# A change to a kernel

A Trainium2 kernel in raw Bass. Each change is traced through the code before it is run; then its result is given, and at the end why.

## The inputs

From the reference program:

~~~python
kernel_name = 'mk_prb_d1_jaxref_r8_6e9a6e'
~~~

The reference program's inputs, by name, type and shape:

~~~text
L0_attn_x: float32 [16, 256, 256]
L0_attn_wq: float32 [256, 256]
L0_attn_wk: float32 [256, 256]
L0_attn_wv: float32 [256, 256]
L0_attn_wo: float32 [256, 256]
L0_attn_fq1_w: float32 [16, 16]
L0_attn_fq1_b: float32 [16]
L0_attn_fq2_w: float32 [16, 16]
L0_attn_fq2_b: float32 [16]
L0_attn_fk1_w: float32 [16, 16]
L0_attn_fk1_b: float32 [16]
L0_attn_fk2_w: float32 [16, 16]
L0_attn_fk2_b: float32 [16]
L0_attn_norm_w: float32 [16]
L0_ffn_router_w: float32 [8, 256]
L0_ffn_gate_w: float32 [8, 512, 256]
L0_ffn_up_w: float32 [8, 512, 256]
L0_ffn_down_w: float32 [8, 256, 512]
~~~

## The kernel

This version passes the check below. Parts that the changes do not touch are left out, as marked.

~~~python
from contextlib import ExitStack
import concourse.bass as bass
from concourse import mybir
from concourse.alu_op_type import AluOpType as ALU
F32 = mybir.dt.float32
F32R = mybir.dt.float32r
BF16 = mybir.dt.bfloat16
I32 = mybir.dt.int32
U32 = mybir.dt.uint32
ACT = mybir.ActivationFunctionType
X_AXIS = mybir.AxisListType.X
P = 128
NT = 4096
D = 256
KC = D // P
BLK = 512
NBLK = NT // BLK
TT = BLK // P
DK = 16
HH = P // DK
PAIRS = HH // 2
NE = 8
# ... lines 23 to 27 left out
AUG = D + NE
FT = 256
SUB = FT // P
MAX_TILES = NT // FT
WE = KC * NI * 2 + IC * D
# ... lines 33 to 38 stand in the diff
        self.eng, self.sem, self.base, self.n = eng, sem, base, 0
    def link(self, ins):
# ... lines 41 to 47 stand in the diff
            return ctx.enter_context(nc.sbuf_tensor(name, shape, dt))
        def ps(name, shape, dt=F32):
            return ctx.enter_context(nc.psum_tensor(name, shape, dt))
# ... lines 51 to 56 left out
        ident = sb("ident", [P, P])
        head_mask = sb("head_mask", [P, HH, DK])
        head_mean = sb("head_mean", [P, P])
        causal = sb("causal", [P, P])
        before = sb("before", [P, P], BF16)
        ones_bf = sb("ones_bf", [P, P], BF16)
# ... lines 63 to 65 left out
        lower_e = sb("lower_e", [P, NE, NE])
        parity = sb("parity", [P, 2])
        parity_b = sb("parity_b", [P, 2])
        eps = sb("eps", [P, 1])
        bq2 = sb("bq2", [P, 1])
# ... lines 71 to 81 stand in the diff
        w_lo = [sb(f"w_lo{i}", [P, WE], F32R) for i in range(2)]
        base = sb("base", [P, TT + 1, NE])
        from_end = sb("from_end", [P, TT])
        tile_no = sb("tile_no", [P, TT])
        idx_acc = sb("idx_acc", [P, NE, 2, NT // P])
# ... lines 87 to 89 left out
        def sb1(name, shape, dt=F32):
            return ph1.enter_context(nc.sbuf_tensor(name, shape, dt))
# ... lines 92 to 98 left out
        ln_o = sb1("ln_o", [P, 2, BLK])
        slot_i = sb1("slot_i", [P, TT, NE], I32)
        lo_i = sb1("lo_i", [P, TT, NE], I32)
        xna = sb1("xna", [P, TT, AUG])
        xT_hi = sb1("xT_hi", [P, KC, BLK], F32R)
        xT_lo = sb1("xT_lo", [P, KC, BLK], F32R)
        t2q = sb1("t2q", [P, 2, BLK])
        t2k = sb1("t2k", [P, 2, 2, BLK])
        q = sb1("q", [P, 2, BLK])
        kz = sb1("kz", [P, 2, 2, BLK])
        kf = sb1("kf", [P, 2, 2, P])
# ... lines 110 to 116 stand in the diff
        on_hi = sb1("on_hi", [P, 2, BLK], F32R)
        on_lo = sb1("on_lo", [P, 2, BLK], F32R)
        xr = sb1("xr", [P, TT, D])
        yout = sb1("yout", [P, TT, D])
        lg = sb1("lg", [P, TT, NE])
# ... lines 122 to 130 left out
        sel = sb1("sel", [P, TT, NE], BF16)
# ... lines 132 to 135 left out
        oh_hi = sb1("oh_hi", [P, TT * NE, NT // P])
        oh_rhs = sb1("oh_rhs", [P, TT * NE, 2, NT // P], BF16)
# ... lines 138 to 146 left out
        gT_hi = sb2("gT_hi", [P, KC, FT], F32R)
        gT_lo = sb2("gT_lo", [P, KC, FT], F32R)
        sg = sb2("sg", [P, IC, FT])
        h = sb2("h", [P, IC, FT])
        h_hi = sb2("h_hi", [P, IC, FT], F32R)
# ... lines 152 to 162 stand in the diff
                 "gi_step gathered xg_free ghi_ok glo_ok gu_ps silu_ok h_free hhi_ok hlo_ok y_ps ya_ok yd_ok "
# ... lines 164 to 177 stand in the diff
        block = ctx.enter_context(nc.Block())
        @block.sync
# ... lines 180 to 188 stand in the diff
                if not last:
                    sp.wait_ge(xn_ok, s + 1)
                    sp.dma_start(xa[:, :, :], x_blk[s + 1]).then_inc(x_in, DMA)
                sp.wait_ge(o_free, 2 * s + 2)
                sp.dma_start(xr[:, :, :], x_blk[s]).then_inc(xr_in, DMA)
                sp.wait_ge(w_ok, s + 1)
                sp.dma_start(table_blk[s], xna[:, :, :]).then_inc(table_in, DMA)
                sp.wait_ge(y_ok, 2 * s + 2)
                sp.dma_start(out_blk[s], yout[:, :, :]).then_inc(yout_free, DMA)
# ... lines 198 to 200 left out
            for e in range(1, NE):
                sp.wait_ge(wsplit, PIECES * e)
                sp.dma_start(w_raw[:, :], wffn[e]).then_inc(w_in, DMA)
        @block.gpsimd
        def _(pool):
            g = nc.gpsimd
            g.memset(ident[:, :], 0.0).then_inc(pool_step, 1)
            g.memset(head_mask[:, :, :], 1.0).then_inc(pool_step, 1)
            g.memset(causal[:, :], 1.0).then_inc(pool_step, 1)
            g.memset(before[:, :], 1.0).then_inc(pool_step, 1)
            g.memset(lower_e[:, :, :], 1.0).then_inc(pool_step, 1)
            pool.wait_ge(pool_step, 5)
# ... lines 213 to 216 left out
            g.affine_select(out=causal[:, :], in_=causal[:, :], compare_op=ALU.is_ge, fill=0.0,
                            base=0, pattern=[[1, P]], channel_multiplier=-1).then_inc(pool_step, 1)
            g.affine_select(out=before[:, :], in_=before[:, :], compare_op=ALU.is_ge, fill=0.0,
                            base=-1, pattern=[[1, P]], channel_multiplier=-1).then_inc(pool_step, 1)
            g.affine_select(out=lower_e[:, :, :], in_=lower_e[:, :, :], compare_op=ALU.is_ge, fill=0.0,
                            base=-1, pattern=[[1, NE], [-1, NE]], channel_multiplier=0).then_inc(pool_step, 1)
            pool.wait_ge(pool_step, 10)
            g.affine_select(out=head_mask[:, :, :], in_=head_mask[:, :, :], compare_op=ALU.is_ge, fill=0.0,
                            base=DK - 1, pattern=[[DK, HH], [0, DK]], channel_multiplier=-1).then_inc(pool_step, 1)
            pool.wait_ge(pool_step, 11)
# ... lines 227 to 238 left out
            g.memset(vz[:, :, :, :, :], 0.0)
            g.memset(yout[:, :, :], 0.0).then_inc(yout_free, DMA)
            g.tensor_scalar(head_mean[:, :], head_mask[:, :, :].rearrange("p h d -> p (h d)"), 1.0 / DK, None,
# ... lines 242 to 254 stand in the diff
                for t in range(TT):
                    last = g.tensor_scalar(oh_rhs[:, t * NE:(t + 1) * NE, 1, :], oh_hi[:, t * NE:(t + 1) * NE, :],
                                           tile_no[:, t:t + 1], None, ALU.mult)
                last.then_inc(oh_ok, 1)
                pool.wait_ge(oh_ok, s + 1)
                pool.sem_inc(pool_gate, 1)
                chain.link(g.tensor_scalar(tile_no[:, :], tile_no[:, :], float(TT), None, ALU.add))
                for half in range(2):
# ... lines 263 to 272 stand in the diff
                wlo = w_lo[par][:, bass.ds(c0, PW)]
                link(g.tensor_copy(whi, raw))
                g.tensor_tensor(wlo, raw, whi.bitcast(F32), ALU.subtract).then_inc(wsplit, 1)
            step = pool.alloc_register("pool_steps")
            pool.reg_mov(step, b_reg)
            def link(ins):
                ins.then_inc(pool_step, 1)
                pool.wait_ge(pool_step, pool.snap(step) + 1)
                pool.reg_add(step, step, 1)
                pool.sem_inc(pool_gate, 1)
            pool.wait_ge(w_in, DMA)
# ... lines 284 to 286 left out
            pool.wait_ge(table_in, DMA * NBLK)
            pool.wait_ge(yout_free, DMA * (NBLK + 1))
# ... lines 289 to 322 left out
            with pool.Fori(0, NE // 2) as ep:
                for par in range(2):
# ... lines 325 to 343 left out
                    for piece in range(1, PIECES):
                        with pool.If(n + PIECES - pool.snap(pieces) < piece + 1):
                            pool.wait_ge(w_free, ep * 2 + (par + 1))
                            pool.wait_ge(w_in, (ep * 2 + (par + 2)) * DMA)
# ... lines 348 to 354 left out
            pool.wait_ge(scattered, (pool.snap(done) + 1) * (SUB * DMA))
        @block.scalar
        def _(act):
            a = nc.scalar
            for f in range(4):
                act.wait_ge(fused_ps, f + 1)
                a.activation(wqk_hi[:, f, :, :].rearrange("p c n -> p (c n)"), A[f][:, :], ACT.Copy).then_inc(setup_act, 1)
            def token_rstd(s):
                act.wait_ge(var_ok, s + 1)
                a.activation(ln_x[:, :], var_eps[:, :], ACT.Ln).then_inc(ln_x_ok, 1)
                act.wait_ge(ln_x_ok, s + 1)
# ... lines 366 to 411 stand in the diff
            done = act.alloc_register("act_tiles")
            act.reg_mov(done, 0)
            def tokens_hi(n):
                act.wait_ge(xg_free, n + 2)
                a.activation(gT_hi[:, :, :].rearrange("p c t -> p (c t)"), A[0][:, :], ACT.Copy).then_inc(ghi_ok, 1)
            tokens_hi(0)
            with act.Fori(0, NE // 2) as ep:
                for par in range(2):
                    n = act.value_load(n_tiles[0:1, bass.ds(ep * 2 + par, 1)], min_val=1, max_val=MAX_TILES)
                    with act.Fori(0, n):
                        t = act.snap(done, min_val=0, max_val=NE * MAX_TILES - 1)
                        for ic in range(IC):
# ... lines 424 to 426 left out
                            a.activation(h_hi[:, ic, :], h[:, ic, :], ACT.Copy).then_inc(hhi_ok, 1)
                        tokens_hi(t + 1)
                        act.wait_ge(y_ps, t * SUB + 1)
                        act.wait_ge(scattered, (t + 3) * (SUB * DMA))
                        a.activation(ybuf[:, 0, :], O[0][:, 0:D], ACT.Copy,
                                     scale=w_tok[:, bass.ds(t * (SUB * NE) + (ep * 2 + par), 1)]).then_inc(ya_ok, 1)
                        act.reg_add(done, done, 1)
        @block.vector
        def _(dve):
            v = nc.vector
            c0 = Chain(dve, setup_dve)
            dve.wait_ge(loads, 3 * DMA)
            dve.wait_ge(masks, 1)
            for f in range(4):
                v.tensor_tensor(feat[:, f, :].rearrange("p (h d) -> p h d", h=HH), head_mask[:, :, :],
                                smalls[:, f * DK:(f + 1) * DK].unsqueeze(1).to_broadcast([P, HH, DK]),
                                ALU.mult).then_inc(feat_ok, 1)
            for par in range(2):
                last = v.tensor_reduce(parity[:, par:par + 1], head_mask[:, par:HH:2, 0:1].rearrange("p h d -> p d h"),
                                       axis=X_AXIS, op=ALU.add)
            c0.link(last)
# ... lines 448 to 460 stand in the diff
                                       wqk_hi[:, f, :, :].rearrange("p c n -> p (c n)").bitcast(F32), ALU.subtract)
                last.then_inc(fused_ok, 1)
            v.memset(mx[:, :], 0.0).then_inc(o_free, 2)
            chain_reg = dve.alloc_register("dve_base")
            dve.reg_mov(chain_reg, 0)
            def norm_stats(s, chain):
                dve.wait_ge(x_in, DMA * s + DMA)
                for t in range(TT):
                    last = v.bn_stats(stats[:, t, :], xa[:, t, :])
                chain.link(last)
                dve.sem_inc(dve_gate, 1)
                for t in range(TT):
                    last = v.bn_aggr(mv[:, t, :], stats[:, t, :])
                chain.link(last)
                v.tensor_scalar(var_eps[:, :], mv[:, :, 1], LN_EPS, None, ALU.add).then_inc(var_ok, 1)
# ... lines 476 to 481 left out
            def norm_apply(s, first=False):
                if not first:
                    dve.wait_ge(table_in, DMA * s)
                    dve.wait_ge(xt_ps, KC * s)
                for t in range(TT):
                    last = v.tensor_scalar(xna[:, t, 0:D], xa[:, t, :], mv[:, t, 0:1], rstd_x[:, t:t + 1],
                                           ALU.subtract, ALU.mult)
                last.then_inc(xn_ok, 1)
# ... lines 490 to 499 stand in the diff
                v.tensor_tensor(ls[:, :, :], lg[:, :, :], mx[:, :].unsqueeze(2).to_broadcast([P, TT, NE]),
                                ALU.subtract).then_inc(ls_ok, 1)
            def softmax_tail(s, chain):
                dve.wait_ge(ex_ok, s + 1)
                chain.link(v.tensor_reduce(sm[:, :], ex[:, :, :], axis=X_AXIS, op=ALU.add))
# ... lines 505 to 516 left out
            def choose(s, chain):
                chain.link(v.tensor_reduce(cum[:, :, :], c_gt[:, :, :, :], axis=X_AXIS, op=ALU.add))
                chain.link(v.tensor_scalar(keep[:, :, :], cum[:, :, :], TOP_P, None, ALU.is_le))
                v.tensor_copy(sel[:, :, :], keep[:, :, :]).then_inc(sel_ok, 1)
                v.tensor_tensor(xna[:, :, D:AUG], pr[:, :, :], keep[:, :, :], ALU.mult).then_inc(w_ok, 1)
            def slots(s, chain):
# ... lines 523 to 526 left out
                v.tensor_tensor(slot[:, :, :], A[2][:, 0:TT * NE].rearrange("p (t e) -> p t e", t=TT),
                                base[:, 0:TT, :], ALU.add).then_inc(rank_ok, 1)
# ... lines 529 to 539 left out
                v.tensor_tensor(oh_hi[:, :, :], hi_iota[:, :].unsqueeze(1).to_broadcast([P, n, NT // P]),
                                hi.unsqueeze(2).to_broadcast([P, n, NT // P]), ALU.is_equal).then_inc(slot_ok, 1)
                v.tensor_scalar(from_end[:, :], from_end[:, :], float(-BLK), None, ALU.add)
                chain.link(v.tensor_copy(base[:, 0, :], base[:, TT, :]))
            def one_hot(s, t):
                ins = v.tensor_tensor(oh_lo[:, t * NE:(t + 1) * NE, :], lo_iota[:, :].unsqueeze(1).to_broadcast([P, NE, P]),
                                      slot_lo[:, t, :].unsqueeze(2).to_broadcast([P, NE, P]), ALU.is_equal)
                if t == TT - 1:
                    ins.then_inc(lo_ok, 1)
            def head_norm(s, half, chain):
                dve.wait_ge(ro_ok, 2 * s + half + 1)
# ... lines 551 to 593 stand in the diff
                v.tensor_tensor(idx_acc[:, :, :, :].rearrange("p e a n -> p (e a n)"),
                                A[3][:, :], idx_acc[:, :, :, :].rearrange("p e a n -> p (e a n)"),
# ... lines 596 to 609 stand in the diff
            chain = Chain(dve, dve_step, None)
            norm_stats(0, chain)
# ... lines 612 to 618 stand in the diff
            block_step(NBLK - 1, True)
            chain = Chain(dve, dve_step, dve.snap(chain_reg))
            dve.wait_ge(idx_ok, NBLK)
            dve.wait_ge(table_in, DMA * NBLK)
            dve.wait_ge(yout_free, DMA * (NBLK + 1))
# ... lines 624 to 637 left out
            def tokens_lo(n):
                dve.wait_ge(ghi_ok, n + 1)
                v.tensor_tensor(gT_lo[:, :, :].rearrange("p c t -> p (c t)"), A[0][:, :],
                                gT_hi[:, :, :].rearrange("p c t -> p (c t)").bitcast(F32), ALU.subtract).then_inc(glo_ok, 1)
# ... lines 642 to 644 left out
            with dve.Fori(0, NE // 2) as ep:
                for par in range(2):
                    n = dve.value_load(n_tiles[0:1, bass.ds(ep * 2 + par, 1)], min_val=1, max_val=MAX_TILES)
                    with dve.Fori(0, n):
                        t = dve.snap(done, min_val=0, max_val=NE * MAX_TILES - 1)
                        for ic in range(IC):
# ... lines 651 to 653 left out
                            v.tensor_tensor(h_lo[:, ic, :], h[:, ic, :], h_hi[:, ic, :].bitcast(F32),
                                            ALU.subtract).then_inc(hlo_ok, 1)
                        tokens_lo(t + 1)
                        dve.wait_ge(y_ps, t * SUB + 2)
                        dve.wait_ge(scattered, (t + 3) * (SUB * DMA))
                        v.tensor_scalar(ybuf[:, 1, :], O[1][:, 0:D],
                                        w_tok[:, bass.ds(t * (SUB * NE) + (NE + par) + ep * 2, 1)], None,
                                        ALU.mult).then_inc(yd_ok, 1)
                        dve.reg_add(done, done, 1)
        @block.tensor
        def _(pe):
            mm = nc.tensor.matmul
            def product(out_ap, l_hi, l_lo, r_hi, r_lo, n, k):
                mm(out_ap, l_hi, r_hi, start=(k == 0), stop=False)
                mm(out_ap, l_hi, r_lo, start=False, stop=False)
                return mm(out_ap, l_lo, r_hi, start=False, stop=(k == n - 1))
            pe.wait_ge(natural, DMA)
            for f in range(4):
                pe.wait_ge(feat_ok, f + 1)
                for kc in range(KC):
                    for hc in range(2):
                        last = mm(A[f][:, kc * D + hc * P:kc * D + hc * P + P], nat[:, f // 2, hc, kc * P:(kc + 1) * P],
                                  feat[:, f, :], start=True, stop=True)
                last.then_inc(fused_ps, 1)
# ... lines 678 to 706 stand in the diff
                    pe.wait_ge(qk_ok, 6 * s + 3 * half + 3)
                rows = slice(32 * g, 32 * g + 32)
                for t in range(2):
# ... lines 710 to 722 stand in the diff
                    tok = slice((2 * b + 1) * P, (2 * b + 2) * P)
                    mm(O[half][:, tok], kv[:, half, b, :], q[:, half, tok], start=True, stop=True, skip_group_check=True)
                pe.wait_ge(s_ok, NGROUP * s + i + 1)
                for t in range(2):
# ... lines 727 to 790 stand in the diff
                    for t in range(TT):
                        n = t * NE + e
# ... lines 793 to 811 stand in the diff
            pe.nop().then_inc(xg_free, 1)
            pe.nop().then_inc(w_free, 1)
            pe.wait_ge(tab_ok, 1)
            pe.wait_ge(o_free, 2 * NBLK + 2)
            done = pe.alloc_register("pe_tiles")
            pe.reg_mov(done, 0)
            def tokens(n):
                pe.wait_ge(gathered, n * (SUB * DMA) + SUB * DMA)
# ... lines 820 to 826 left out
            with pe.Fori(0, NE // 2) as ep:
                for par in range(2):
# ... lines 829 to 831 left out
                    with pe.Fori(0, n):
# ... lines 833 to 845 left out
                        for ic in range(IC):
                            pe.wait_ge(hlo_ok, t * IC + (ic + 1))
                            w = slice(down0 + ic * D, down0 + (ic + 1) * D)
                            for sub in range(SUB):
                                tok = slice(sub * P, (sub + 1) * P)
# ... lines 851 to 855 left out
                    pe.wait_ge(y_ps, pe.snap(done) * SUB)
                    pe.nop().then_inc(w_free, 1)
def kernel(**inputs):
# ... lines 859 to 862 left out
    by_row = lambda w: w.reshape(KC, P, -1).transpose(1, 0, 2)
    heads = lambda v: np.tile(v, (HH, 1))
    arrays = {
        "x": a["x"].reshape(NT, D),
# ... lines 867 to 874 stand in the diff
    }
    arrays = {n: np.ascontiguousarray(v) for n, v in arrays.items()}
    nc = bacc.Bacc("TRN2", target_bir_lowering=False, num_devices=1)
# ... lines 878 to 880 left out
    build(nc, out=out, **args)
    r = run_bass_kernel_spmd(nc, [arrays], core_ids=[0])
    return r.results[0]["out"].reshape(inputs["L0_attn_x"].shape)
~~~

## The check

Each version is built for the chip and then run in the instruction-level simulator with its race detector on. The run must end, and the outputs must be finite and agree with the reference within bounds. A version can fail by a data race, a semaphore race, a deadlock, NaN or inf, wrong values, a read of memory that it has not written, or a refusal by the build. The simulator fills memory that was never written with NaN and refuses most reads of bytes that still belong to an earlier tile. The race detector takes semaphore waits and drains, with what follows from them, as order. Queue order serves between TensorE's matmuls and transposes, except in the row-tile case below; on another engine it does not order a compute instruction's write after an earlier compute instruction's read, whatever the distance. It also counts as data races, when nothing orders them, two engines on one PSUM bank and 32-partition quadrant, reads included; two matmuls from different row tiles of one tiling mode into one bank and quadrant; and two Pool instructions in which different Q7 cores both read or both write the same 16 partitions, the cores being counted from each operand's start partition. A wait on an engine's compute instruction covers its earlier compute instructions. Most reads of SBUF or PSUM bytes last written under another tensor's name are refused, padding included.

## Change 1, to the kernel above

~~~diff
--- before.py
+++ after.py
@@ -33,6 +33,7 @@
 PIECES = 4
 PW = WE // PIECES
 NGROUP = 2 * 2 * PAIRS
+NS = 4
 DMA = 16
 class Chain:
     def __init__(self, eng, sem, base=None):
@@ -41,7 +42,7 @@
         ins.then_inc(self.sem, 1)
         self.n += 1
         self.eng.wait_ge(self.sem, self.n if self.base is None else self.base + self.n)
-def build(nc, x, wqk_nat, small, wvo, router, wffn, out):
+def build(nc, x, wqk_nat, small, wvr, wo, wffn, out):
     ctx = ExitStack()
     with ctx:
         def sb(name, shape, dt=F32):
@@ -71,11 +72,10 @@
         smalls = sb("smalls", [P, 4 * DK + 5])
         wqk_hi = sb("wqk_hi", [P, 4, KC, D], F32R)
         wqk_lo = sb("wqk_lo", [P, 4, KC, D], F32R)
-        wvo_hi = sb("wvo_hi", [P, 2, KC, D], F32R)
-        wvo_lo = sb("wvo_lo", [P, 2, KC, D], F32R)
-        rt_raw = sb("rt_raw", [P, KC, NE])
-        rt_hi = sb("rt_hi", [P, KC, NE], F32R)
-        rt_lo = sb("rt_lo", [P, KC, NE], F32R)
+        wvr_hi = sb("wvr_hi", [P, KC, AUG], F32R)
+        wvr_lo = sb("wvr_lo", [P, KC, AUG], F32R)
+        wo_hi = sb("wo_hi", [P, KC, D], F32R)
+        wo_lo = sb("wo_lo", [P, KC, D], F32R)
         feat = sb("feat", [P, 4, P])
         w_raw = sb("w_raw", [P, WE])
         w_hi = [sb(f"w_hi{i}", [P, WE], F32R) for i in range(2)]
@@ -110,7 +110,7 @@
         k_tok = sb1("k_tok", [P, 2, 2, P])
         kv = sb1("kv", [P, 2, 2, P])
         vz = sb1("vz", [P, TT, 2 * PAIRS, 4, DK])
-        s_sb = sb1("s_sb", [P, 2, 4, P])
+        s_sb = sb1("s_sb", [P, NS, 4, P])
         sq = sb1("sq", [P, 2, BLK])
         rstd_o = sb1("rstd_o", [P, 2, BLK])
         on = sb1("on", [P, 2, BLK])
@@ -152,11 +152,14 @@
         h_lo = sb2("h_lo", [P, IC, FT], F32R)
         ybuf = sb2("ybuf", [P, SUB, D])
         w_tok = sb2("w_tok", [P, (NE * MAX_TILES + 1) * SUB * NE])
-        A = [ps(f"A{i}", [P, 512]) for i in range(4)]
+        A_all = ps("A_all", [P, 4, 512])
+        A = [A_all[:, i, :] for i in range(4)]
         S = [ps(f"S{i}", [P, 512]) for i in range(2)]
+        scores_banks = S + A[0:2]
+        values_banks = [A[2], A[3], A[0], A[1]]
         O = [ps(f"O{i}", [P, 512]) for i in range(2)]
         names = ("loads natural masks feat_ok fused_ps fused_ok split_ok setup_dve setup_act "
-                 "x_in xn_ok xt_ps xhi_ok xlo_ok lg_ps lg_ok proj_ps t2_ok qk_ok v_ok kf_ok kt_ps kt_ok kv_ps kv_ok "
+                 "x_in xn_ok xt_ps xhi_ok xlo_ok lg_ok proj_ps t2_ok qk_ok v_ps v_ok kf_ok kt_ps kt_ok kv_ps kv_ok "
                  "s_ps s_ok pv_ps sq_ok ms_ps ro_ok var_ok rs0_ok ln_x_ok ln_o_ok on_ok onhi_ok onlo_ok wo_ps o_free xr_in yout_free y_ok "
                  "ls_ok ex_ok sel_ok rank_ps rank_ok slot_ok lo_ok oh_ok idx_ps idx_ok w_ok table_in "
                  "dve_step pool_step act_step tab_ok w_in wsplit w_free "
@@ -164,14 +167,15 @@
                  "wt_ok scattered pool_gate dve_gate pe_gate")
         sems = {n: sem(n) for n in names.split()}
         (loads, natural, masks, feat_ok, fused_ps, fused_ok, split_ok, setup_dve, setup_act,
-         x_in, xn_ok, xt_ps, xhi_ok, xlo_ok, lg_ps, lg_ok, proj_ps, t2_ok, qk_ok, v_ok, kf_ok, kt_ps, kt_ok, kv_ps, kv_ok,
+         x_in, xn_ok, xt_ps, xhi_ok, xlo_ok, lg_ok, proj_ps, t2_ok, qk_ok, v_ps, v_ok, kf_ok, kt_ps, kt_ok, kv_ps, kv_ok,
          s_ps, s_ok, pv_ps, sq_ok, ms_ps, ro_ok, var_ok, rs0_ok, ln_x_ok, ln_o_ok, on_ok, onhi_ok, onlo_ok, wo_ps, o_free, xr_in, yout_free, y_ok,
          ls_ok, ex_ok, sel_ok, rank_ps, rank_ok, slot_ok, lo_ok, oh_ok, idx_ps, idx_ok, w_ok, table_in,
          dve_step, pool_step, act_step, tab_ok, w_in, wsplit, w_free,
          gi_step, gathered, xg_free, ghi_ok, glo_ok, gu_ps, silu_ok, h_free, hhi_ok, hlo_ok, y_ps, ya_ok, yd_ok,
          wt_ok, scattered, pool_gate, dve_gate, pe_gate) = [sems[n] for n in names.split()]
         nat = w_raw[:, 0:2 * KC * D].rearrange("p (m c k) -> p m c k", m=2, c=KC)
-        vo_raw = w_raw[:, 2 * KC * D:4 * KC * D].rearrange("p (m c k) -> p m c k", m=2, c=KC)
+        wvr_raw = w_raw[:, 2 * KC * D:2 * KC * D + KC * AUG].rearrange("p (c k) -> p c k", c=KC)
+        wo_raw = w_raw[:, 2 * KC * D + KC * AUG:3 * KC * D + KC * AUG].rearrange("p (c k) -> p c k", c=KC)
         down0 = 2 * KC * NI
         def bank_gu(ic):
             return (A[1], A[2], A[3], S[0])[ic]
@@ -180,9 +184,9 @@
         def _(sp):
             sp.dma_start(xa[:, :, :], x_blk[0]).then_inc(x_in, DMA)
             sp.dma_start(smalls[:, :], small).then_inc(loads, DMA)
-            sp.dma_start(rt_raw[:, :, :], router).then_inc(loads, DMA)
             sp.dma_start(nat, wqk_nat).then_inc(natural, DMA)
-            sp.dma_start(vo_raw, wvo).then_inc(loads, DMA)
+            sp.dma_start(wvr_raw, wvr).then_inc(loads, DMA)
+            sp.dma_start(wo_raw, wo).then_inc(loads, DMA)
             sp.wait_ge(split_ok, 2)
             sp.dma_start(w_raw[:, :], wffn[0]).then_inc(w_in, DMA)
             def block_step(s, last):
@@ -242,13 +246,14 @@
                             ALU.mult).then_inc(masks, 1)
             b_reg = pool.alloc_register("pool_base")
             pool.reg_mov(b_reg, 11)
-            def block_step(s):
-                chain = Chain(pool, pool_step, pool.snap(b_reg))
+            def first_keys(s):
                 for half in range(2):
                     pool.wait_ge(qk_ok, 6 * s + 3 * half + 3)
                     first = [kz[:, half, par, :].rearrange("p (b c m) -> p b c m", b=2, c=2)[:, :, 0, :]
                              for par in range(2)]
                     g.tensor_tensor(kf[:, half, :, :], first[0], first[1], ALU.add).then_inc(kf_ok, 1)
+            def block_step(s, last):
+                chain = Chain(pool, pool_step, pool.snap(b_reg))
                 pool.wait_ge(slot_ok, s + 1)
                 pool.sem_inc(pool_gate, 1)
                 g.tensor_scalar(oh_rhs[:, :, 0, :], oh_hi[:, :, :], part[:, 0:1], None, ALU.mult)
@@ -263,10 +268,13 @@
                     pool.wait_ge(onhi_ok, 2 * s + half + 1)
                     g.tensor_tensor(on_lo[:, half, :], on[:, half, :], on_hi[:, half, :].bitcast(F32),
                                     ALU.subtract).then_inc(onlo_ok, 1)
+                if not last:
+                    first_keys(s + 1)
                 pool.reg_add(b_reg, b_reg, chain.n)
+            first_keys(0)
             with pool.Fori(0, NBLK - 1) as s:
-                block_step(s)
-            block_step(NBLK - 1)
+                block_step(s, False)
+            block_step(NBLK - 1, True)
             def split_piece(par, c0):
                 raw = w_raw[:, bass.ds(c0, PW)]
                 whi = w_hi[par][:, bass.ds(c0, PW)]
@@ -366,46 +374,51 @@
                 a.activation(rstd_x[:, :], ln_x[:, :], ACT.Exp, scale=-0.5).then_inc(rs0_ok, 1)
             def head_rstd(s, half):
                 act.wait_ge(ms_ps, 2 * s + half + 1)
-                a.activation(ln_o[:, half, :], (A[0] if half == 0 else A[2])[:, :], ACT.Ln, bias=eps[:, 0:1]).then_inc(ln_o_ok, 1)
+                a.activation(ln_o[:, half, :], A[3 - half][:, :], ACT.Ln, bias=eps[:, 0:1]).then_inc(ln_o_ok, 1)
                 act.wait_ge(ln_o_ok, 2 * s + half + 1)
                 a.activation(rstd_o[:, half, :], ln_o[:, half, :], ACT.Exp, scale=-0.5).then_inc(ro_ok, 1)
+            def heads_hi(s, half):
+                act.wait_ge(on_ok, 2 * s + half + 1)
+                a.activation(on_hi[:, half, :], on[:, half, :], ACT.Copy).then_inc(onhi_ok, 1)
             def front(s):
                 for c in range(KC):
                     act.wait_ge(xt_ps, KC * s + c + 1)
-                    a.activation(xT_hi[:, c, :], A[c][:, :], ACT.Copy).then_inc(xhi_ok, 1)
-            def block_step(s, last):
+                    a.activation(xT_hi[:, c, :], S[c][:, :], ACT.Copy).then_inc(xhi_ok, 1)
+            def second_maps(s):
                 for half in range(2):
-                    act.wait_ge(proj_ps, 6 * s + 2 * half + 1)
-                    if not last or True:
-                        a.activation(t2q[:, half, :], A[1][:, :], ACT.Identity, bias=bq2[:, 0:1],
-                                     scale=DK ** -0.5).then_inc(t2_ok, 1)
-                    act.wait_ge(proj_ps, 6 * s + 2 * half + 2)
+                    act.wait_ge(proj_ps, 4 * s + 2 * half + 1)
+                    a.activation(t2q[:, half, :], A[1][:, :], ACT.Identity, bias=bq2[:, 0:1],
+                                 scale=DK ** -0.5).then_inc(t2_ok, 1)
+                    act.wait_ge(proj_ps, 4 * s + 2 * half + 2)
                     for par in range(2):
                         a.activation(t2k[:, half, par, :], A[3][:, :], ACT.Identity, bias=parity_b[:, par:par + 1],
                                      scale=parity[:, par:par + 1]).then_inc(t2_ok, 1)
-                for i in range(2):
-                    act.wait_ge(proj_ps, 6 * s + 5 + i)
-                    for j in range(2):
-                        o = vz[:, 2 * i + j, :, 0:4:3, :]
-                        last_v = a.activation(o, A[i][:, j * D:(j + 1) * D].rearrange("p (g e d) -> p g e d", e=2, d=DK),
-                                              ACT.Copy)
-                    last_v.then_inc(v_ok, 1)
+            def block_step(s, last):
+                for t in range(TT):
+                    act.wait_ge(v_ps, TT * s + t + 1)
+                    a.activation(vz[:, t, :, 0:4:3, :], values_banks[t][:, 0:D].rearrange("p (g e d) -> p g e d", e=2, d=DK),
+                                 ACT.Copy).then_inc(v_ok, 1)
                 act.wait_ge(kt_ps, s + 1)
                 a.activation(k_tok[:, :, :, :].rearrange("p a b m -> p (a b m)"), A[2][:, :], ACT.Copy).then_inc(kt_ok, 1)
                 act.wait_ge(ls_ok, s + 1)
                 a.activation(ex[:, :, :], ls[:, :, :], ACT.Exp).then_inc(ex_ok, 1)
-                for half in range(2):
-                    act.wait_ge(pv_ps, NGROUP * s + NGROUP // 2 * (half + 1))
-                    a.activation(sq[:, half, :], O[half][:, :], ACT.Square).then_inc(sq_ok, 1)
-                    if half == 1 and not last:
-                        front(s + 1)
-                    head_rstd(s, half)
-                    act.wait_ge(on_ok, 2 * s + half + 1)
-                    a.activation(on_hi[:, half, :], on[:, half, :], ACT.Copy).then_inc(onhi_ok, 1)
-                    if half == 0 and not last:
-                        token_rstd(s + 1)
+                if not last:
+                    token_rstd(s + 1)
+                act.wait_ge(pv_ps, NGROUP * s + NGROUP // 2)
+                a.activation(sq[:, 0, :], O[0][:, :], ACT.Square).then_inc(sq_ok, 1)
+                head_rstd(s, 0)
+                heads_hi(s, 0)
+                if not last:
+                    front(s + 1)
+                act.wait_ge(pv_ps, NGROUP * s + NGROUP)
+                a.activation(sq[:, 1, :], O[1][:, :], ACT.Square).then_inc(sq_ok, 1)
+                head_rstd(s, 1)
+                heads_hi(s, 1)
+                if not last:
+                    second_maps(s + 1)
             token_rstd(0)
             front(0)
+            second_maps(0)
             with act.Fori(0, NBLK - 1) as s:
                 block_step(s, False)
             block_step(NBLK - 1, True)
@@ -448,13 +461,13 @@
             v.tensor_scalar(parity_b[:, :], parity[:, :], smalls[:, 4 * DK + 3:4 * DK + 4], None, ALU.mult)
             v.tensor_scalar(bq2[:, :], smalls[:, 4 * DK + 1:4 * DK + 2], DK ** -0.5, None, ALU.mult)
             for c in range(KC):
-                last = v.tensor_scalar(vo_raw[:, 1, c, :], vo_raw[:, 1, c, :], smalls[:, 4 * DK + 4:4 * DK + 5], None,
+                last = v.tensor_scalar(wo_raw[:, c, :], wo_raw[:, c, :], smalls[:, 4 * DK + 4:4 * DK + 5], None,
                                        ALU.mult)
             c0.link(last)
-            v.tensor_copy(wvo_hi[:, :, :, :], vo_raw)
-            c0.link(v.tensor_copy(rt_hi[:, :, :], rt_raw[:, :, :]))
-            v.tensor_tensor(wvo_lo[:, :, :, :], vo_raw, wvo_hi[:, :, :, :].bitcast(F32), ALU.subtract).then_inc(split_ok, 1)
-            v.tensor_tensor(rt_lo[:, :, :], rt_raw[:, :, :], rt_hi[:, :, :].bitcast(F32), ALU.subtract)
+            v.tensor_copy(wvr_hi[:, :, :], wvr_raw)
+            c0.link(v.tensor_copy(wo_hi[:, :, :], wo_raw))
+            v.tensor_tensor(wvr_lo[:, :, :], wvr_raw, wvr_hi[:, :, :].bitcast(F32), ALU.subtract)
+            v.tensor_tensor(wo_lo[:, :, :], wo_raw, wo_hi[:, :, :].bitcast(F32), ALU.subtract).then_inc(split_ok, 1)
             for f in range(4):
                 dve.wait_ge(setup_act, f + 1)
                 last = v.tensor_tensor(wqk_lo[:, f, :, :].rearrange("p c n -> p (c n)"), A[f][:, :],
@@ -490,10 +503,24 @@
             def front_tail(s):
                 for c in range(KC):
                     dve.wait_ge(xhi_ok, KC * s + c + 1)
-                    v.tensor_tensor(xT_lo[:, c, :], A[c][:, :], xT_hi[:, c, :].bitcast(F32), ALU.subtract).then_inc(xlo_ok, 1)
-            def logits_copy(s, chain):
-                dve.wait_ge(lg_ps, s + 1)
-                v.tensor_copy(lg[:, :, :].rearrange("p t e -> p (t e)"), A[3][:, 0:TT * NE]).then_inc(lg_ok, 1)
+                    v.tensor_tensor(xT_lo[:, c, :], S[c][:, :], xT_hi[:, c, :].bitcast(F32), ALU.subtract).then_inc(xlo_ok, 1)
+            def logits_out(s):
+                dve.wait_ge(v_ps, TT * s + TT)
+                v.tensor_copy(lg[:, 0:2, :], A_all[:, 2:4, D:AUG])
+                v.tensor_copy(lg[:, 2:4, :], A_all[:, 0:2, D:AUG]).then_inc(lg_ok, 1)
+            def queries_keys(s):
+                for half in range(2):
+                    dve.wait_ge(t2_ok, 6 * s + 3 * half + 1)
+                    v.scalar_tensor_tensor(q[:, half, :], A[0][:, :], smalls[:, 4 * DK:4 * DK + 1], t2q[:, half, :],
+                                           ALU.add, ALU.mult).then_inc(qk_ok, 1)
+                    for par in range(2):
+                        dve.wait_ge(t2_ok, 6 * s + 3 * half + 2 + par)
+                        v.scalar_tensor_tensor(kz[:, half, par, :], A[2][:, :], smalls[:, 4 * DK + 2:4 * DK + 3],
+                                               t2k[:, half, par, :], ALU.add, ALU.mult).then_inc(qk_ok, 1)
+            def masked_scores(s, i):
+                dve.wait_ge(s_ps, NGROUP * s + i + 1)
+                v.tensor_tensor(s_sb[:, i % NS, :, :], scores_banks[i % NS][:, :].rearrange("p (n c) -> p n c", n=4),
+                                causal[:, :].unsqueeze(1).to_broadcast([P, 4, P]), ALU.mult).then_inc(s_ok, 1)
             def softmax_head(s, chain):
                 dve.wait_ge(lg_ok, s + 1)
                 chain.link(v.tensor_reduce(mx[:, :], lg[:, :, :], axis=X_AXIS, op=ALU.max))
@@ -551,43 +578,35 @@
                 v.tensor_tensor(on[:, half, :], O[half][:, :], rstd_o[:, half, :], ALU.mult).then_inc(on_ok, 1)
             def block_step(s, last):
                 chain = Chain(dve, dve_step, dve.snap(chain_reg))
-                for half in range(2):
-                    dve.wait_ge(t2_ok, 6 * s + 3 * half + 1)
-                    v.scalar_tensor_tensor(q[:, half, :], A[0][:, :], smalls[:, 4 * DK:4 * DK + 1], t2q[:, half, :],
-                                           ALU.add, ALU.mult).then_inc(qk_ok, 1)
-                    for par in range(2):
-                        dve.wait_ge(t2_ok, 6 * s + 3 * half + 2 + par)
-                        v.scalar_tensor_tensor(kz[:, half, par, :], A[2][:, :], smalls[:, 4 * DK + 2:4 * DK + 3],
-                                               t2k[:, half, par, :], ALU.add, ALU.mult).then_inc(qk_ok, 1)
-                dve.wait_ge(kv_ps, s + 1)
-                v.tensor_tensor(kv[:, :, :, :].rearrange("p a b m -> p (a b) m"),
-                                A[3][:, :].rearrange("p (n m) -> p n m", n=4),
-                                head_mask[:, :, :].rearrange("p h d -> p (h d)").unsqueeze(1).to_broadcast([P, 4, P]),
-                                ALU.mult).then_inc(kv_ok, 1)
+                logits_out(s)
                 for i in range(NGROUP):
-                    dve.wait_ge(s_ps, NGROUP * s + i + 1)
-                    v.tensor_tensor(s_sb[:, i % 2, :, :], S[i % 2][:, :].rearrange("p (n c) -> p n c", n=4),
-                                    causal[:, :].unsqueeze(1).to_broadcast([P, 4, P]), ALU.mult).then_inc(s_ok, 1)
+                    masked_scores(s, i)
                     if i == 1:
+                        dve.wait_ge(kv_ps, s + 1)
+                        v.tensor_tensor(kv[:, :, :, :].rearrange("p a b m -> p (a b) m"),
+                                        A[3][:, :].rearrange("p (n m) -> p n m", n=4),
+                                        head_mask[:, :, :].rearrange("p h d -> p (h d)").unsqueeze(1).to_broadcast([P, 4, P]),
+                                        ALU.mult).then_inc(kv_ok, 1)
+                    if i == 2:
                         softmax_head(s, chain)
-                    if i == 2:
+                    if i == 3:
                         softmax_tail(s, chain)
-                    if i == 3:
+                    if i == 4:
                         ranked_before(chain)
-                    if i == 4:
+                    if i == 5:
                         choose(s, chain)
-                    if i == 5:
+                    if i == 6 and not last:
+                        norm_stats(s + 1, chain)
+                    if i == 7:
                         slots(s, chain)
-                    if 6 <= i < 6 + TT:
-                        one_hot(s, i - 6)
-                    if i == 10:
-                        head_norm(s, 0, chain)
-                    if i == 11 and not last:
-                        norm_stats(s + 1, chain)
-                    if i == 12 and not last:
+                    if i == 8 and not last:
                         norm_refine(s + 1, chain)
+                    if 9 <= i < 9 + TT:
+                        one_hot(s, i - 9)
                     if i == 13 and not last:
                         norm_apply(s + 1)
+                    if i == 14:
+                        head_norm(s, 0, chain)
                 if not last:
                     front_tail(s + 1)
                 dve.wait_ge(idx_ps, s + 1)
@@ -596,14 +615,13 @@
                                 ALU.add).then_inc(idx_ok, 1)
                 head_norm(s, 1, chain)
                 if not last:
-                    logits_copy(s + 1, chain)
+                    queries_keys(s + 1)
                 dve.wait_ge(xr_in, DMA * s + DMA)
                 dve.wait_ge(yout_free, DMA * s + DMA)
                 for i in range(2):
                     dve.wait_ge(wo_ps, 2 * s + i + 1)
-                    o = v.tensor_tensor(yout[:, 2 * i:2 * i + 2, :], O[i][:, :].rearrange("p (t d) -> p t d", t=2),
-                                        xr[:, 2 * i:2 * i + 2, :], ALU.add)
-                    o.then_inc(y_ok, 1)
+                    v.tensor_tensor(yout[:, 2 * i:2 * i + 2, :], O[i][:, :].rearrange("p (t d) -> p t d", t=2),
+                                    xr[:, 2 * i:2 * i + 2, :], ALU.add).then_inc(y_ok, 1)
                 chain.link(v.memset(stats[:, 0, 0:1], 0.0))
                 v.memset(stats[:, 0, 1:2], 0.0).then_inc(o_free, 2)
                 dve.reg_add(chain_reg, chain_reg, chain.n)
@@ -612,7 +630,7 @@
             norm_refine(0, chain)
             norm_apply(0, True)
             front_tail(0)
-            logits_copy(0, chain)
+            queries_keys(0)
             dve.reg_mov(chain_reg, chain.n)
             with dve.Fori(0, NBLK - 1) as s:
                 block_step(s, False)
@@ -678,29 +696,30 @@
             pe.wait_ge(fused_ps, 4)
             pe.nop().then_inc(split_ok, 1)
             pe.wait_ge(fused_ok, 4)
-            def transposes(s, first=False):
+            def transposes(s, c):
                 pe.wait_ge(xn_ok, s + 1)
-                if not first:
-                    pe.wait_ge(on_ok, 2 * s - 1)
-                for c in range(KC):
-                    for t in range(TT):
-                        last = nc.tensor.transpose(A[c][:, t * P:(t + 1) * P], xna[:, t, c * P:(c + 1) * P], ident[:, :])
-                    last.then_inc(xt_ps, 1)
-            def logits(s, first=False):
-                pe.wait_ge(xlo_ok, KC * s + KC)
-                if not first:
-                    pe.wait_ge(idx_ok, s)
                 for t in range(TT):
-                    for c in range(KC):
-                        tok = slice(t * P, (t + 1) * P)
-                        last = product(A[3][:, t * NE:(t + 1) * NE], xT_hi[:, c, tok], xT_lo[:, c, tok],
-                                       rt_hi[:, c, :], rt_lo[:, c, :], KC, c)
-                last.then_inc(lg_ps, 1)
+                    last = nc.tensor.transpose(S[c][:, t * P:(t + 1) * P], xna[:, t, c * P:(c + 1) * P], ident[:, :])
+                last.then_inc(xt_ps, 1)
             def project(bank, f, half):
                 w = slice(half * P, (half + 1) * P)
                 for c in range(KC):
                     last = product(bank[:, :], wqk_hi[:, f, c, w], wqk_lo[:, f, c, w], xT_hi[:, c, :], xT_lo[:, c, :], KC, c)
                 return last
+            def projections(s, first=False):
+                pe.wait_ge(xlo_ok, KC * s + KC)
+                for half in range(2):
+                    if half == 1:
+                        pe.wait_ge(qk_ok, 6 * s + 1)
+                    project(A[0], 0, half)
+                    project(A[1], 1, half).then_inc(proj_ps, 1)
+                    if half == 1:
+                        pe.wait_ge(qk_ok, 6 * s + 3)
+                    elif not first:
+                        pe.wait_ge(ln_o_ok, 2 * s)
+                        pe.wait_ge(idx_ok, s)
+                    project(A[2], 2, half)
+                    project(A[3], 3, half).then_inc(proj_ps, 1)
             def scores(s, i):
                 half, b, g = i // 8, i // 4 % 2, i % 4
                 if i % 8 == 0:
@@ -710,13 +729,12 @@
                     tok = slice((2 * b + t) * P, (2 * b + t + 1) * P)
                     for par in range(2):
                         n = 2 * t + par
-                        last = mm(S[i % 2][:, n * P:(n + 1) * P], kz[rows, half, par, tok], q[rows, half, tok],
+                        last = mm(scores_banks[i % NS][:, n * P:(n + 1) * P], kz[rows, half, par, tok], q[rows, half, tok],
                                   start=True, stop=True, tile_position=(32 * g, 0))
                 last.then_inc(s_ps, 1)
             def values(s, i):
                 half, b, g = i // 8, i // 4 % 2, i % 4
                 if i == 0:
-                    pe.wait_ge(v_ok, 2 * s + 2)
                     pe.wait_ge(kv_ok, s + 1)
                     pe.wait_ge(o_free, 2 * s + 2)
                 if i % 4 == 0:
@@ -727,64 +745,16 @@
                     tok = slice((2 * b + t) * P, (2 * b + t + 1) * P)
                     for par in range(2):
                         w = vz[:, 2 * b + t, half * PAIRS + g, 2 * par:2 * par + 2, :].rearrange("p a d -> p (a d)")
-                        last = mm(O[half][32 * g:32 * g + 32, tok], w, s_sb[:, i % 2, 2 * t + par, :],
+                        last = mm(O[half][32 * g:32 * g + 32, tok], w, s_sb[:, i % NS, 2 * t + par, :],
                                   start=False, stop=True, skip_group_check=True, tile_position=(0, 32 * g))
                 last.then_inc(pv_ps, 1)
             def mean_squares(s, half):
                 pe.wait_ge(sq_ok, 2 * s + half + 1)
                 if half == 1:
                     pe.wait_ge(rank_ok, s + 1)
-                mm((A[0] if half == 0 else A[2])[:, :], head_mean[:, :], sq[:, half, :], start=True,
-                   stop=True).then_inc(ms_ps, 1)
-            def block_step(s, last):
-                pe.wait_ge(lg_ok, s + 1)
-                for half in range(2):
-                    if half == 1:
-                        pe.wait_ge(qk_ok, 6 * s + 1)
-                    project(A[0], 0, half)
-                    project(A[1], 1, half).then_inc(proj_ps, 1)
-                    if half == 1:
-                        pe.wait_ge(qk_ok, 6 * s + 3)
-                    project(A[2], 2, half)
-                    project(A[3], 3, half).then_inc(proj_ps, 1)
-                pe.wait_ge(qk_ok, 6 * s + 4)
-                for t in range(TT):
-                    tok = slice(t * P, (t + 1) * P)
-                    for c in range(KC):
-                        o = product(A[t // 2][:, t % 2 * D:(t % 2 + 1) * D], xT_hi[:, c, tok], xT_lo[:, c, tok],
-                                    wvo_hi[:, 0, c, :], wvo_lo[:, 0, c, :], KC, c)
-                    if t % 2:
-                        o.then_inc(proj_ps, 1)
-                pe.wait_ge(kf_ok, 2 * s + 2)
-                pe.wait_ge(qk_ok, 6 * s + 6)
-                for half in range(2):
-                    for b in range(2):
-                        o = nc.tensor.transpose(A[2][:, (2 * half + b) * P:(2 * half + b + 1) * P], kf[:, half, b, :],
-                                                ident[:, :])
-                o.then_inc(kt_ps, 1)
-                scores(s, 0)
-                scores(s, 1)
-                pe.wait_ge(kt_ok, s + 1)
-                pe.wait_ge(v_ok, 2 * s + 2)
-                for half in range(2):
-                    for b in range(2):
-                        rhs = vz[:, 2 * b, half * PAIRS:(half + 1) * PAIRS, 0:4:3, :]
-                        o = mm(A[3][:, (2 * half + b) * P:(2 * half + b + 1) * P], k_tok[:, half, b, :], rhs,
-                               start=True, stop=True)
-                o.then_inc(kv_ps, 1)
-                for i in range(NGROUP):
-                    values(s, i)
-                    if i + 2 < NGROUP:
-                        scores(s, i + 2)
-                    if i == 5:
-                        pe.wait_ge(sel_ok, s + 1)
-                        chosen = sel[:, :, :].rearrange("p t e -> p (t e)")
-                        mm(A[2][:, 0:TT * NE], before[:, :], chosen, start=True, stop=True)
-                        mm(A[2][:, TT * NE:2 * TT * NE], ones_bf[:, :], chosen, start=True, stop=True).then_inc(rank_ps, 1)
-                    if i == 8:
-                        mean_squares(s, 0)
-                if not last:
-                    transposes(s + 1)
+                mm(A[3 - half][:, :], head_mean[:, :], sq[:, half, :], start=True, stop=True).then_inc(ms_ps, 1)
+            def slot_tokens(s):
+                pe.wait_ge(ln_o_ok, 2 * s + 1)
                 pe.wait_ge(oh_ok, s + 1)
                 pe.wait_ge(lo_ok, s + 1)
                 for e in range(NE):
@@ -793,19 +763,64 @@
                         o = mm(A[3][:, e * 64:(e + 1) * 64], oh_lo[:, n, :],
                                oh_rhs[:, n, :, :].rearrange("p a n -> p (a n)"), start=(t == 0), stop=(t == TT - 1))
                 o.then_inc(idx_ps, 1)
-                mean_squares(s, 1)
-                if not last:
-                    logits(s + 1)
+            def output_projection(s):
                 pe.wait_ge(onlo_ok, 2 * s + 2)
                 for t in range(TT):
                     tok = slice(t * P, (t + 1) * P)
                     for half in range(2):
                         o = product(O[t // 2][:, t % 2 * D:(t % 2 + 1) * D], on_hi[:, half, tok], on_lo[:, half, tok],
-                                    wvo_hi[:, 1, half, :], wvo_lo[:, 1, half, :], 2, half)
+                                    wo_hi[:, half, :], wo_lo[:, half, :], 2, half)
                     if t % 2:
                         o.then_inc(wo_ps, 1)
-            transposes(0, True)
-            logits(0, True)
+            def block_step(s, last):
+                for t in range(TT):
+                    tok = slice(t * P, (t + 1) * P)
+                    if t == 0:
+                        pe.wait_ge(qk_ok, 6 * s + 6)
+                    for c in range(KC):
+                        o = product(values_banks[t][:, 0:AUG], xT_hi[:, c, tok], xT_lo[:, c, tok],
+                                    wvr_hi[:, c, :], wvr_lo[:, c, :], KC, c)
+                    o.then_inc(v_ps, 1)
+                scores(s, 0)
+                pe.wait_ge(kf_ok, 2 * s + 2)
+                pe.wait_ge(v_ok, TT * s + TT)
+                pe.wait_ge(lg_ok, s + 1)
+                for half in range(2):
+                    for b in range(2):
+                        o = nc.tensor.transpose(A[2][:, (2 * half + b) * P:(2 * half + b + 1) * P], kf[:, half, b, :],
+                                                ident[:, :])
+                o.then_inc(kt_ps, 1)
+                scores(s, 1)
+                scores(s, 2)
+                pe.wait_ge(kt_ok, s + 1)
+                for half in range(2):
+                    for b in range(2):
+                        rhs = vz[:, 2 * b, half * PAIRS:(half + 1) * PAIRS, 0:4:3, :]
+                        o = mm(A[3][:, (2 * half + b) * P:(2 * half + b + 1) * P], k_tok[:, half, b, :], rhs,
+                               start=True, stop=True)
+                o.then_inc(kv_ps, 1)
+                scores(s, 3)
+                for i in range(NGROUP):
+                    values(s, i)
+                    if i + NS < NGROUP:
+                        scores(s, i + NS)
+                    if i == 3:
+                        pe.wait_ge(sel_ok, s + 1)
+                        chosen = sel[:, :, :].rearrange("p t e -> p (t e)")
+                        mm(A[2][:, 0:TT * NE], before[:, :], chosen, start=True, stop=True)
+                        mm(A[2][:, TT * NE:2 * TT * NE], ones_bf[:, :], chosen, start=True, stop=True).then_inc(rank_ps, 1)
+                    if i == 9:
+                        mean_squares(s, 0)
+                    if 12 <= i < 12 + KC and not last:
+                        transposes(s + 1, i - 12)
+                slot_tokens(s)
+                mean_squares(s, 1)
+                if not last:
+                    projections(s + 1)
+                output_projection(s)
+            for c in range(KC):
+                transposes(0, c)
+            projections(0, True)
             with pe.Fori(0, NBLK - 1) as s:
                 block_step(s, False)
             block_step(NBLK - 1, True)
@@ -867,8 +882,8 @@
         "wqk_nat": np.stack([by_row(a["wq"]), by_row(a["wk"])], 1),
         "small": np.concatenate([heads(a[n].T) for n in ("fq1_w", "fq2_w", "fk1_w", "fk2_w")]
                                 + [heads(a[n][:, None]) for n in ("fq1_b", "fq2_b", "fk1_b", "fk2_b", "norm_w")], 1),
-        "wvo": np.stack([by_row(a["wv"].T), by_row(a["wo"].T)], 1),
-        "router": by_row(a["router_w"].T),
+        "wvr": by_row(np.concatenate([a["wv"].T, a["router_w"].T], 1)),
+        "wo": by_row(a["wo"].T),
         "wffn": np.concatenate([
             w.transpose(0, 2, 1).reshape(NE, -1, P, w.shape[1]).transpose(0, 2, 1, 3).reshape(NE, P, -1)
             for w in (a["gate_w"], a["up_w"], a["down_w"])], 2),
~~~

### Trace

1. Hunks in order.
- `NS = 4`; `build` takes `wvr`, `wo` in place of `wvo`, `router`.
- SBUF: `wvr_hi/lo` [P,2,264] and `wo_hi/lo` [P,2,256] replace `wvo_*` and `rt_*`; `s_sb` grows from 2 to 4 slots.
- PSUM: `A_all` [P,4,512] with `A[i]` as slices; `scores_banks` = S0,S1,A0,A1; `values_banks` = A2,A3,A0,A1. `lg_ps` is dropped and `v_ps` added.
- Sync: `wvr_raw` and `wo_raw` are loaded into `w_raw`.
- Pool: `first_keys` runs one block ahead.
- ACT: `front` reads S; `second_maps` runs one block ahead; V is copied per token tile; `head_rstd` reads A3 then A2.
- DVE: new split code, `logits_out`, `queries_keys` moved to the block end, `masked_scores` over four banks, a new schedule for i = 0..15.
- PE: transposes into S, projections ahead, V and logits in one product, four-deep scores.
- Host: `wvr` and `wo` arrays.

2. Weights. `nat` fills `w_raw` columns 0 to 1023, `wvr_raw` 1024 to 1551, `wo_raw` 1552 to 2063. `loads` receives small, wvr and wo, so `dve.wait_ge(loads, 3 * DMA)` still has the right count. `wo_raw` is scaled and linked, then both hi copies precede the linked wait, and the lo subtractions follow. `split_ok` sits on the last subtraction, and a wait on an engine's compute instruction covers its earlier compute instructions, so overwriting `w_raw` with expert 0 is ordered after these reads. Host shapes agree: 256 + 8 = 264 = AUG.

3. PSUM space. `A_all` takes 4 × 2048 bytes, S two banks and O two banks, 8 in all. One product writes 264 fp32 = 1056 bytes, inside a bank. `A_all[:, 2:4, D:AUG]` is a [P,2,8] read across two banks by VectorE with an SBUF output, one PSUM input; its shape matches `lg[:, 0:2, :]`. Token tiles 0,1 lie in A2,A3 and 2,3 in A0,A1, so the values are right.

4. Projections, block 0. Half 0 writes A0,A1 then A2,A3. Half 1 waits `qk_ok` 1 before A0,A1: `q` was written after `t2_ok` 1, so ACT has read A1 and DVE A0. Before A2,A3 it waits `qk_ok` 3, which follows `t2_ok` 3, so A3 was read by both ACT maps. `proj_ps` rises by 4 per block, matching `4 * s + 2 * half + 1`. `t2_ok` and `qk_ok` rise by 6 each. The setup readers of A are covered by `pe.wait_ge(fused_ok, 4)`.

5. V and logits, block 0. Before t = 0, PE waits `qk_ok` 6; then four products go to A2, A3, A0, A1, each ending in `o.then_inc(v_ps, 1)`. Between the four, PE waits on nothing.
ACT: `act.wait_ge(v_ps, TT * s + t + 1)`, then an activation reading `values_banks[t][:, 0:D]`; that is A2 after 1, A3 after 2, A0 after 3, A1 after 4.
DVE: `dve.wait_ge(v_ps, TT * s + TT)`, that is 4, then one copy reading A2,A3 and one reading A0,A1.
Is ACT ordered against DVE on these banks? Columns 0:256 and 256:264 are disjoint, but the bank and all four quadrants are the same. The Trainium skill's PSUM page says that a ScalarE read with a VectorE read in one bank and quadrant raises the collision error, even at disjoint columns.

6. Search for an ordering edge in step 5. ACT's completion is posted on `v_ok`. Its waiter is PE, `pe.wait_ge(v_ok, TT * s + TT)`, after `scores(s, 0)` and before the key transposes. `logits_out` does not wait on `v_ok`, and nothing before it in DVE does. `v_ps` 4 comes from PE, which has not waited on `v_ok` for this block. In the other direction, DVE posts `lg_ok`, waited on by PE and by DVE itself, not by ACT before its V copies. So ACT's read of A1 and DVE's second copy are released by the same increment, `v_ps` 4, on two engines. On a timing view too: ACT's t = 3 copy starts at that increment and lasts several hundred ns by the skill's ACTIVATE figures, while DVE's two copies of 16 elements per partition start together with it. The pair stands unordered in block 0 and in every later block.

7. Could a deadlock come first? Block 0: DVE's i = 0 needs `scores(0)`, issued without further waits. The `kv` product needs `kt_ok`, from ACT after its V copies. At i = 1, DVE waits `kv_ps`; PE has issued scores 0,1,2 before it, which need nothing from DVE past `lg_ok`. At PE i = 3, `sel_ok` needs DVE i = 5, hence `scores(5)`, issued after `values(1)`. DVE's `slots` at i = 7 needs `rank_ps`, issued right after that. PE i = 9 needs `sq_ok`: ACT first passes `token_rstd(s + 1)`, fed by `norm_stats` at DVE i = 6, then `pv_ps` 8. PE i = 12 needs `xn_ok` from DVE i = 13, which needs `scores(13)`, issued after `values(9)`. DVE i = 14 needs `ro_ok`, from `mean_squares(0)` at PE i = 9. No cycle shows; the unprinted parts of `norm_refine` and `slots` are not judged.

8. Remaining bank reuse. `scores(2)` into A0 follows `v_ok` and `lg_ok`. Transposes into S0 at i = 12 follow `values(12)`, whose `s_ok` 13 covers DVE's last S0 read; S1 likewise at i = 13. `mean_squares(0)` into A3 follows `kv_ok`; `slot_tokens` into A3 follows `ln_o_ok` 2s+1; `mean_squares(1)` into A2 follows `rank_ok`. Next projections: A0,A1 follow `s_ok` 15 and 16; A2 waits `ln_o_ok` 2s and A3 `idx_ok` s, both counted in the new block's s. `scores` gives each bank one fixed row tile g = i % 4, so different row tiles do not meet in one bank there.

9. Early work in SBUF. `queries_keys(s + 1)` overwrites `q` and `kz` only after `t2_ok`, itself after the new `proj_ps`, which PE issues after its last scores and values. `first_keys(s + 1)` waits for the new `qk_ok`, so the old `kf` transposes are done. `s_sb` slot i % 4 is rewritten after `s_ps` i+1, issued after `values(i - 4)`. These close.

10. Weighing. Indices, counts and values look sound, and no wait cycle appears. The fault found is ACT's V copies against DVE's `logits_out` on banks A0 to A3, without an edge, in the first block and before any output. Forecast: the race detector reports a PSUM bank conflict there.

Verdict before the run: it fails with a data race (chance of passing: 6 in 100).

### Result

The version failed with a data race.

~~~text
PsumBankConflict: PSUM bank conflict (core 0): DVE READ(A_all) and the earlier Activation READ(A_all) both use PSUM bank 2, partitions 0-31, and nothing orders them: the earlier instruction is Activation instruction #15 and engine DVE is only synchronized with Activation instructions through #14.
Prior Instruction I-821 : ACT Activation wait:S[v_ps]>=R[Activation_tmp_818] out=[dt.float32@vz_set:[[2048, 128], [64, 8], [48, 2], [1, 16]]] in=[dt.float32@A_all_set+1024:[[2048, 128], [1, 256]], 0, 1, 0] func=ActivationFunctionType.Copy  update:S[v_ok]++1
Current Instruction I-1190 : DVE TensorCopy wait:S[v_ps]>=R[DVE_tmp_1187] out=[dt.float32@lg_set:[[32, 128], [1, 16]]] in=[dt.float32@A_all_set+1280:[[2048, 128], [512, 2], [1, 8]]] 
~~~

## Trying a fix

Steps 5 and 6 found this fault. DVE I-1190, first copy of `logits_out`, reads A_all at +1280; Activation #15, I-821, reads A[2] at +1024. Both wait on `v_ps`, and DVE is synchronized only through #14. The copies need `v_ok` at `TT * s + TT`, which covers all four ACT reads.

~~~diff
--- before.py
+++ after.py
@@ -506,5 +506,5 @@
                     v.tensor_tensor(xT_lo[:, c, :], S[c][:, :], xT_hi[:, c, :].bitcast(F32), ALU.subtract).then_inc(xlo_ok, 1)
             def logits_out(s):
-                dve.wait_ge(v_ps, TT * s + TT)
+                dve.wait_ge(v_ok, TT * s + TT)
                 v.tensor_copy(lg[:, 0:2, :], A_all[:, 2:4, D:AUG])
                 v.tensor_copy(lg[:, 2:4, :], A_all[:, 0:2, D:AUG]).then_inc(lg_ok, 1)
~~~

ACT reaches its fourth `v_ok` increment only after `v_ps` 4s+4, so the new wait orders both DVE copies after PE's products and all four ACT reads. ACT needs nothing from `logits_out` before that, so no cycle arises. The next block's increments follow `qk_ok` from DVE. The bank reuse further on looks closed; left-out lines of `slots` and `norm_refine`, or a fault hidden so far, are the remaining risk. Chance of passing: 88 in 100.

The patched version deadlocked.

~~~text
DeadlockException: Deadlock detected!
simulate(): machine quiescent with 8 timeline(s) still parked — deadlock:
  The program has branches, so an instruction said to be still to come may never run.
  Core 0: PE is stuck at I-3005 (FusedRegOps, just before kernel.py:790): kf_ok (Sem120) is 2 and must be >= 4. Everything found on this core that adds to it has run; PL I-146 (TensorTensor, kernel.py:254) is the last in program order.
  Core 0: DVE is stuck at I-1201 (TensorTensor, kernel.py:522): s_ps (Sem125) is 17 and must be >= 18. PE I-1972 (Matmult, kernel.py:732) adds 1 on each pass of its loop, and PE is stuck in that loop at I-3005; 31 more instructions would add to it.
[cut]
~~~

### A second try, on top of the first

The run is past the first conflict: no bank race is reported and block 1 is reached, so another fault now shows. PE at I-3005 needs `kf_ok` 4, that is `2 * s + 2` for s = 1, and it is 2, the two increments of `first_keys(0)`. DVE's wait for `s_ps` 18 follows from it, since PE is held before `scores(s, 1)`. In Pool's `block_step(s, last)` the assignment `last = g.tensor_scalar(oh_rhs...)` rebinds the parameter to an instruction. That is true, so the change's new `if not last:` never emits `first_keys(s + 1)`, even in the loop. The message agrees: all that adds to `kf_ok` has run. The instruction needs its own name; the printed DVE, ACT and PE `block_step` bodies do not rebind `last`. The message is cut after DVE.

~~~diff
--- before.py
+++ after.py
@@ -259,7 +259,7 @@
                 g.tensor_scalar(oh_rhs[:, :, 0, :], oh_hi[:, :, :], part[:, 0:1], None, ALU.mult)
                 for t in range(TT):
-                    last = g.tensor_scalar(oh_rhs[:, t * NE:(t + 1) * NE, 1, :], oh_hi[:, t * NE:(t + 1) * NE, :],
+                    scaled = g.tensor_scalar(oh_rhs[:, t * NE:(t + 1) * NE, 1, :], oh_hi[:, t * NE:(t + 1) * NE, :],
                                            tile_no[:, t:t + 1], None, ALU.mult)
-                last.then_inc(oh_ok, 1)
+                scaled.then_inc(oh_ok, 1)
                 pool.wait_ge(oh_ok, s + 1)
                 pool.sem_inc(pool_gate, 1)
~~~

`last` keeps its False in the loop, so `first_keys(s + 1)` is emitted and `kf_ok` gains 2 per block, 2 * NBLK in all; the final call adds none. Pool's waits on `qk_ok` come after both `on_lo` parts, so PE's output projection is not held. The old `kf` was read before the new `qk_ok`. Blocks after the first now run for the first time, so a hidden race there or in left-out lines is the risk. Chance of passing: 87 in 100.

The patched version passed the check.

The first run shows that the `v_ok` wait removes the reported conflict and lets block 1 start; the second passes with the rename added, but was not run on a chip. Together they cure both faults. The wait is wider than one copy needs: the first copy in `logits_out`, which reads A2 and A3, needs `v_ok` only at `TT * s + 2`, yet waits for ACT's reads of A0 and A1 too.

## Why change 1 failed

Two engines on one PSUM bank and quadrant at the same time collide, reads included, even at disjoint columns, as the Trainium skill's PSUM page says; the check counts such a pair as a race when nothing orders it. A count from the producer orders neither reader after the other. Before the change the logits were written to A3 by a product of their own and read there by DVE alone, with `lg_ps` and `logits_copy`; only ACT read the V products in A0 and A1.

A chip would likely be harmed: ACT's A1 read and DVE's copies are released by the same `v_ps` 4, and the page reports that colliding reads mostly return wrong data (this kernel: not run).

The second fault has its own rule: a Python `if` is decided while the kernel is being built, on whatever the name holds at that point. The old Pool `block_step(s)` had no `last` parameter and no test of it, so the local name did no harm.

The trace in hindsight. The forecast of a data race was right; steps 5 and 6 decided it. Step 6 dwells on A1 and the second copy; the message names A2 and the first, which step 10's "banks A0 to A3" includes.

Steps 1, 7, 9 and 10 miss the shadowed name. Step 1's "runs one block ahead" and step 9's "`first_keys(s + 1)` waits for the new `qk_ok`" take for granted a call that is never emitted. Step 7's search and step 10's "no wait cycle appears" look for a cycle, and step 7 follows block 0 only; the stall in block 1 is a missing increment, as the first patched run showed. Step 10's "counts" that "look sound" is therefore false for `kf_ok`, which gets no increment after `first_keys(0)`.

To carry over. When two results are merged into one PSUM bank with readers on two engines, check that waits, direct or through other engines, order one reader after the other's completion; a wait on the producer alone does not. When a function gains a parameter, check that no local assignment in its body reuses that name before the test.
